# A change to a kernel

A Trainium2 kernel in raw Bass. Each change is traced through the code before it is run; then its result is given, and at the end why.

## The inputs

The reference program's inputs, by name, type and shape:

~~~text
x: float32 [3125, 128]
src: int32 [100000]
dst: int32 [100000]
L0_gnn_Wl0: float32 [128, 256]
L0_gnn_bl0: float32 [256]
L0_gnn_Wr0: float32 [128, 256]
L0_gnn_Wl1: float32 [256, 128]
L0_gnn_bl1: float32 [128]
L0_gnn_Wr1: float32 [256, 128]
L0_gnn_scale0: float32 []
L0_gnn_scale1: float32 []
L1_gnn_in_W: float32 [128, 128]
L1_gnn_in_b: float32 [128]
L1_gnn_dn_W: float32 [3, 128, 128]
L1_gnn_dn_b: float32 [3, 128]
L1_gnn_dn_g: float32 [3, 128]
L1_gnn_dn_beta: float32 [3, 128]
L1_gnn_pool_w: float32 [3, 128]
L1_gnn_bot_W: float32 [128, 128]
L1_gnn_bot_b: float32 [128]
L1_gnn_up_W: float32 [3, 256, 128]
L1_gnn_up_b: float32 [3, 128]
L1_gnn_up_g: float32 [3, 128]
L1_gnn_up_beta: float32 [3, 128]
L1_gnn_out_W: float32 [128, 128]
L1_gnn_out_b: float32 [128]
~~~

## The kernel

This version passes the check below. Parts that the changes do not touch are left out, as marked.

~~~python
from contextlib import ExitStack
import concourse.bass as bass
from concourse import mybir
ALU = mybir.AluOpType
ACT = mybir.ActivationFunctionType
AX = mybir.AxisListType
F32 = mybir.dt.float32
F16 = mybir.dt.float16
BF16 = mybir.dt.bfloat16
FP8 = mybir.dt.float8e4
I32 = mybir.dt.int32
U32 = mybir.dt.uint32
P = 128
NODES, FEAT, EDGES = 3125, 128, 100000
TILES = -(-NODES // P)
TAIL = NODES - (TILES - 1) * P
PAD = TILES * P
BLOCKS = 7
BLOCK = 448
COLS = BLOCKS * BLOCK
assert NODES <= COLS <= PAD
WIN = 8
WINDOWS = COLS // WIN
SLOTS = 384
CHUNKS = SLOTS // P
GRAIN = 32
# ... lines 27 to 35 stand in the diff
SUMS = [("agg", 0), ("agg", 1), ("agg", 2), ("deg", 0), ("agg", 3), ("agg", 4), ("deg", 1), ("agg", 5), ("deg", 2),
        ("agg", 6), ("deg", 3)] + [("agg", u) for u in range(7, 12)]
LEVEL_NODES = (NODES, NODES // 2, NODES // 4, NODES // 8)
CONVS = (("in", 0, 0, 1, None), ("dn", 0, 1, 1, 0), ("dn", 1, 2, 1, 1), ("dn", 2, 3, 1, 2), ("bot", 3, 4, 1, None),
         ("up", 2, 5, 2, 0), ("up", 1, 7, 2, 1), ("up", 0, 9, 2, 2), ("out", 0, 11, 1, None))
W_SLOTS = 12
POOLED = (2, 3, 4)
UNSCALED = (1, 5)
FIRST_UNIT = 3
V_IN_B, V_DN_B, V_DN_G, V_DN_BETA, V_POOL, V_BOT_B, V_UP_B, V_UP_G, V_UP_BETA, V_OUT_B = 0, 1, 4, 7, 10, 13, 14, 17, 20, 23
V_ROWS = 24
UNIT_SCALE = 8192.0
RSQRT_MAGIC = 1597463007.0
GROUPS4 = [(t, min(4, TILES - t)) for t in range(0, TILES, 4)]
# ... lines 50 to 57 left out
def gnn_kernel(nc, a, out):
    with ExitStack() as ctx:
        def sb(name, shape, dt):
            return ctx.enter_context(nc.sbuf_tensor(name, shape, dt))
        def sem(name):
            return ctx.enter_context(nc.semaphore(name))
        def dram(name, shape, dt):
            return nc.dram_tensor(name, shape, dt, kind="Internal").ap()
        last_row = dram("last_row", (EDGES // GRAIN,), F32)
        src_table = dram("src_table", (ROWS, SLOTS), I32)
        dst_table = dram("dst_table", (ROWS, SLOTS), I32)
# ... lines 69 to 71 left out
        adj = sb("adj", [P, TILES * PAD], FP8)
        region1 = sb("region1", [P, 6400], F32)
        region2 = sb("region2", [P, 6400], F32)
        region3 = sb("region3", [P, 6400], F32)
        ident = sb("ident", [P, P], F32)
        iota_lo = sb("iota_lo", [P, P], BF16)
        iota_key = sb("iota_key", [P, KEYS], BF16)
        win_base = sb("win_base", [P, GROUPS], F32)
        scalars = sb("scalars", [P, 2, CHUNKS, PER_IT], F32)
        row_f = sb("row_f", [P, GROUPS], F32)
        row_i = sb("row_i", [P, GROUPS], U32)
        uncovered = sb("uncovered", [P, GROUPS], F32)
        minus15 = sb("minus15", [P, 1], F32)
        excess = sb("excess", [P, WINDOWS // 2], F32)
        parts = sb("parts", [P, 6400], F32)
        nodebuf = sb("nodebuf", [P, PAD], F32)
        weights = sb("weights", [P, W_SLOTS, P], F32)
        scales = sb("scales", [P, 2], F32)
        vec_rows = sb("vec_rows", [V_ROWS, P], F32)
        vecs = sb("vecs", [P, V_ROWS], F32)
        ones = sb("ones", [P, P], F32)
        bounds = sb("bounds", [P, W_SLOTS], F32)
        fit = sb("fit", [P, 9], F32)
        unfit = sb("unfit", [P, 9], F32)
        bn = sb("bn", [P, 8], F32)
# ... lines 97 to 100 left out
        pool_norm = sb("pool_norm", [P, 3], F32)
        steps_iota = sb("steps_iota", [P, 4, FAN], F32)
        search = sb("search", [P, 64], F32)
# ... lines 104 to 125 left out
        h0t, agg0t = region2[:, 0:PAD], region2[:, PAD:2 * PAD]
        parts0 = parts[:, 0:3200].bitcast(F16).rearrange("p (t k f) -> p t k f", t=TILES, k=2)
        parts1 = parts[:, :].bitcast(F16).rearrange("p (t k f) -> p t k f", t=TILES, k=2)
        squares = parts[:, 3200:6400]
        out0 = region1[:, :].rearrange("p (t f) -> p t f", t=TILES)
        h1t = region2[:, :].rearrange("p (m n) -> p m n", m=2)
        agg1t = region1[:, :].rearrange("p (m n) -> p m n", m=2)
        squares1 = parts[:, :].rearrange("p (m n) -> p m n", m=2)
        junk0 = parts[:, 3200:6400].bitcast(BF16).rearrange("p (t f) -> p t f", t=TILES)
        junk1 = region3[:, 0:3200].bitcast(BF16).rearrange("p (t f) -> p t f", t=TILES)
        junk2 = parts[:, 0:1600].bitcast(BF16).rearrange("p (t f) -> p t f", t=TILES)
        proj_tmp = region3[:, 6400 - 512:6400].rearrange("p (r f) -> p r f", r=2)
        out1 = region3[:, 0:PAD]
        nodes_t = region2[:, 0:PAD]
        agg_t = region2[:, PAD:2 * PAD]
        skip_t = region1[:, 0:PAD]
# ... lines 142 to 147 stand in the diff
        last_all = region1[:, 1024:1024 + EDGES // GRAIN]
        compared = region2[:, 0:EDGES // GRAIN]
        edge_src = region2[:, 3200:3200 + GROUPS * SLOTS].bitcast(I32).rearrange("p (g s) -> p g s", g=GROUPS)
        edge_dst = region2[:, 4800:4800 + GROUPS * SLOTS].bitcast(I32).rearrange("p (g s) -> p g s", g=GROUPS)
        work = [region1[:, 4352 + SLOTS * k:4352 + SLOTS * (k + 1)] for k in range(4)]
        lo_rows = region2[:, 0:GROUPS * SLOTS].rearrange("p (g s) -> p g s", g=GROUPS)
        key_rows = region2[:, 1600:1600 + GROUPS * SLOTS].rearrange("p (g s) -> p g s", g=GROUPS)
# ... lines 155 to 163 stand in the diff
        table_in = sem("table_in")
        last_picked = sem("last_picked")
        last_out = sem("last_out")
        last_back = sem("last_back")
        pool_step = sem("pool_step")
        consts_ready = sem("consts_ready")
        rows_known = sem("rows_known")
        gathered = [sem(f"gathered{g}") for g in range(GROUPS)]
        keyed = sem("keyed")
        turned = sem("turned")
        by_edge_ready = sem("by_edge_ready")
        dve_step = sem("dve_step")
        hot_ready = sem("hot_ready")
# ... lines 177 to 182 stand in the diff
        pads_zeroed = sem("pads_zeroed")
        x_in = sem("x_in")
        weights_in = sem("weights_in")
        vec_turned = sem("vec_turned")
        abs_ready = sem("abs_ready")
        bound_ready = sem("bound_ready")
        diag_ready = sem("diag_ready")
        row_ready = sem("row_ready")
# ... lines 191 to 198 left out
        h0t_ready = sem("h0t_ready")
# ... lines 200 to 208 left out
        blocks_out = sem("blocks_out")
        agg_zeroed = sem("agg_zeroed")
        sq_ready = sem("sq_ready")
# ... lines 212 to 238 left out
        weights_fit = sem("weights_fit")
# ... lines 240 to 245 left out
        flag_sums_out = sem("flag_sums_out")
# ... lines 247 to 258 left out
        N_WEIGHTS = 15
        def row_of(vector):
            return vector.rearrange("(o n) -> o n", o=1)
        def load_x(eng, signal):
            whole = (TILES - 1) * P
            eng.dma_start(nodebuf[:, 0:whole].rearrange("p (t f) -> p t f", f=FEAT),
                          a["x"][0:whole, :].rearrange("(t p) f -> p t f", p=P)).then_inc(signal, DMA)
            eng.dma_start(nodebuf[0:TAIL, whole:PAD], a["x"][whole:NODES, :]).then_inc(signal, DMA)
# ... lines 267 to 280 stand in the diff
            loaded = 0
            for i, (kind, level, slot, slots, norm) in enumerate(CONVS):
                if i == 0 or i in POOLED:
                    sp.wait_ge(dkrows_ready, level + 1)
                    sp.dma_start(dk_dram[level], dk_rows).then_inc(dk_out, DMA)
                    sp.wait_ge(dk_out, DMA * (level + 1))
                row = dk_dram[level].rearrange("(v t) p -> v (t p)", v=2)
                if i == 0 or CONVS[i - 1][1] != level:
                    if i == 0:
                        sp.wait_ge(proj_done, 2 * TILES)
                    sp.wait_ge(blocks_out, BLOCKS * (FIRST_UNIT + i))
                    sp.dma_start(d_all, row[0:1, 0:COLS].broadcast_to((P, COLS))).then_inc(db_in, DMA)
                    if level > 0:
                        sp.wait_ge(xt_ready, i)
                        sp.dma_start(k_all, row[1:2, 0:COLS].broadcast_to((P, COLS))).then_inc(kb_in, DMA)
                if kind == "up":
                    sp.wait_ge(xs_out, DMA * 3)
                    sp.wait_ge(hw_ready, len(GROUPS4) * i)
                    sp.dma_start(skip_t, xs_dram[level]).then_inc(xs_in, DMA)
                if i in (1, 2, 3):
                    sp.wait_ge(xt_ready, i + 1)
                    sp.dma_start(xs_dram[level], nodes_t).then_inc(xs_out, DMA)
            sp.wait_ge(final_ready, len(GROUPS4))
# ... lines 304 to 306 left out
            sp.dma_start(out[whole:NODES, :], nodebuf[0:TAIL, whole:PAD]).then_inc(stored, DMA)
            sp.wait_ge(stored, 2 * DMA)
        @block.gpsimd
        def _(pool):
            pool.memset(ident[:], 0.0).then_inc(pool_step, 1)
# ... lines 312 to 320 left out
            pool.memset(minus15[:], -15.0).then_inc(consts_ready, 1)
            pool.memset(ones[:], 1.0).then_inc(consts_ready, 1)
            for n, step in enumerate((4096, 256, 16, 1)):
# ... lines 324 to 327 left out
            pool.memset(adj_words[:, :, COLS // 4:PAD // 4], 0).then_inc(adj_placed, 1)
            pool.wait_ge(rows_known, 1)
            pool.wait_ge(table_in, 4 * DMA)
            for g in range(GROUPS):
                for rows, table in ((edge_src, src_table), (edge_dst, dst_table)):
# ... lines 333 to 343 stand in the diff
                pool.iota(gen_cols, pattern=[[1, COLS]], base=0, channel_multiplier=0,
                          allow_small_or_imprecise_dtypes=True).then_inc(gen_const, 1)
# ... lines 346 to 349 left out
                for ids, edges in ((gen_all_src, a["src"]), (gen_all_dst, a["dst"])):
                    pool.dma_start(ids[0:EP, :], edges.rearrange("(p c) -> p c", p=EP)).then_inc(gen_ids_in, DMA)
                pool.wait_ge(gen_ids_in, 2 * DMA)
                tables = 0
                for n, (what, which) in enumerate(SUMS):
# ... lines 355 to 376 left out
                    def self_loops(t):
                        pool.tensor_scalar(gen_hot, gen_cols, gen_nodes[:, t:t + 1], None, ALU.is_equal).then_inc(gen_hot_ready, 1)
                    self_loops(0)
                    with pool.Fori(0, EC) as c:
                        pool.wait_ge(gen_used, c + (n * GEN_STEPS + 1))
                        pool.wait_ge(flag_ready, 1)
                        pool.tensor_copy(gen_src[0:EP, :], gen_all_src[0:EP, bass.ds(c, 1)]).then_inc(gen_ids_ready, 1)
                        pool.tensor_copy(gen_dst_f[0:EP, :], gen_all_dst[0:EP, bass.ds(c, 1)]).then_inc(gen_ids_ready, 1)
# ... lines 385 to 395 left out
        def _(dve):
            steps = [0]
            def step(ins):
                ins.then_inc(dve_step, 1)
                steps[0] += 1
                dve.wait_ge(dve_step, steps[0])
            def rsqrt(to, of, half):
                v = nc.vector
                step(v.tensor_scalar(half.bitcast(I32), of.bitcast(I32), 1, None, ALU.logical_shift_right))
                step(v.tensor_scalar(to.bitcast(I32), half.bitcast(I32), -1.0, RSQRT_MAGIC, ALU.mult, ALU.add))
                for _ in range(4):
                    step(v.tensor_tensor(half, to, to, ALU.mult))
                    step(v.scalar_tensor_tensor(half, half, -0.5, of, ALU.mult, ALU.mult))
                    step(v.scalar_tensor_tensor(to, half, 1.5, to, ALU.add, ALU.mult))
# ... lines 410 to 415 left out
            def layernorm(src, to, junk, n):
# ... lines 417 to 424 left out
                rsqrt(inv, total, tiny[:, 11, :])
                return nc.vector.scalar_tensor_tensor(tiles(to), tiles(src), 0.0, per_node(inv), ALU.max, ALU.mult)
            def fit_powers(c0, c1, psum_cols):
                bits = bn[:, 0:1] if c1 - c0 == 1 else tiny[:, 10, 0:c1 - c0]
                f, u = fit[:, c0:c1], unfit[:, c0:c1]
                step(nc.vector.tensor_scalar(bits, psum_cols, 2.0 ** -100, None, ALU.max))
# ... lines 431 to 442 stand in the diff
                dve.wait_ge(weights_fit, fitted[0])
            dve.wait_ge(edges_in, DMA)
# ... lines 445 to 450 stand in the diff
            step(nc.vector.tensor_reduce(tiny[:, 2, :], tiles(region3[:, 0:PAD]), AX.X, ALU.add))
            norm0 = tiny[:, 3, :]
# ... lines 453 to 488 stand in the diff
                late, outside = work[2], work[3]
                loc = key_rows[:, g, :]
                nc.vector.tensor_scalar(low, edge_src[:, g, :], P - 1, None, ALU.bitwise_and)
                nc.vector.tensor_scalar(high, edge_src[:, g, :], 7, 3, ALU.logical_shift_right, ALU.logical_shift_left)
                step(nc.vector.tensor_scalar(loc, edge_dst[:, g, :], win_base[:, g:g + 1], None, ALU.subtract))
                nc.vector.tensor_copy(lo_rows[:, g, :], low)
                step(nc.vector.tensor_scalar(late, loc, float(WIN), None, ALU.is_ge))
                step(nc.vector.scalar_tensor_tensor(outside, loc, 0.0, late, ALU.is_lt, ALU.max,
                                                    accum_out=uncovered[:, g:g + 1]))
                step(nc.vector.tensor_tensor(loc, loc, high, ALU.add))
                nc.vector.scalar_tensor_tensor(loc, outside, 4096.0, loc, ALU.mult, ALU.add).then_inc(keyed, 1)
# ... lines 500 to 515 stand in the diff
                if t == 0:
                    diag = adj[:, 0:n * (PAD + P)].rearrange("p (t n) -> p t n", t=n)[:, :, 0:P]
                    one = ident[:, :].rearrange("p (o n) -> p o n", o=1).broadcast_to((P, n, P))
                else:
                    diag, one = adj[:, o:o + P], ident[:]
                nc.vector.tensor_tensor(diag, diag, one, ALU.add, saturate=False).then_inc(adj_ready, 1)
            def degrees(level):
                with dve.If(general > 0):
# ... lines 524 to 527 left out
                    for b in range(BLOCKS):
                        nc.vector.tensor_copy(gen_degrees[:, b * BLOCK:(b + 1) * BLOCK], psum[:, b, 0:BLOCK]).then_inc(gen_degrees_back, 1)
                    dve.wait_ge(gen_degrees_back, (BLOCKS + 1) * (level + 1))
# ... lines 531 to 541 left out
            def blocks_of(unit, b0, b1, take):
                for b in range(b0, b1):
                    if b in (0, 4):
                        dve.wait_ge(agg_half, 2 * unit + (1 if b == 0 else 2))
                    take(b).then_inc(blocks_out, 1)
            def first_agg(to):
                return lambda b: nc.vector.tensor_scalar(to[:, b * BLOCK:(b + 1) * BLOCK], psum[:, b, 0:BLOCK],
                                                         1.0 / UNIT_SCALE, None, ALU.mult)
            def project(layer, n, width, bias, factor, to):
                for t in range(TILES):
# ... lines 552 to 554 left out
                    step(nc.vector.tensor_tensor(tmp, psum[:, t % 4, 256:256 + width], bias[:], ALU.add))
                    nc.vector.scalar_tensor_tensor(to[:, t, :], psum[:, t % 4, 0:width], factor[:, t:t + 1], tmp,
                                                   ALU.mult, ALU.add).then_inc(proj_done, 1)
            def agg_factor(layer, norm):
# ... lines 559 to 561 left out
                inverse_norms(factor, other, total)
                step(nc.vector.tensor_scalar(factor, factor, scales[:, layer:layer + 1], None, ALU.mult))
                step(nc.vector.tensor_tensor(factor, factor, norm, ALU.mult))
# ... lines 565 to 575 stand in the diff
            step(nc.vector.memset(dcol[:, 0, 1, :], 1.0))
            step(nc.vector.memset(dcol[:, 0, 1, TILES - 1:TILES], 0.0))
            step(nc.vector.memset(dcol[0:TAIL, 0, 1, TILES - 1:TILES], 1.0))
# ... lines 579 to 585 stand in the diff
            dve.wait_ge(ss_ready, 1)
            inverse_norms(tiny[:, 5, :], tiny[:, 6, :], tiny[:, 8, :])
# ... lines 588 to 611 left out
            layernorm(out1, out1, region1[:, 0:PAD], 2).then_inc(h2_ready, 1)
            dve.wait_ge(h2_ready, 1)
            degrees(0)
            dve.wait_ge(h2t_ready, len(GROUPS4))
# ... lines 616 to 678 left out
            for i, (kind, level, slot, slots, norm) in enumerate(CONVS):
# ... lines 680 to 703 left out
                dve.wait_ge(blocks_out, BLOCKS * (unit + 1))
# ... lines 705 to 716 left out
                else:
                    g, beta, bias = ((V_DN_G, V_DN_BETA, V_DN_B) if kind == "dn" else (V_UP_G, V_UP_BETA, V_UP_B))
# ... lines 719 to 731 left out
                    rsqrt(gain, inv, half)
# ... lines 733 to 741 left out
            for g, (t0, n) in enumerate(GROUPS4):
                dve.wait_ge(final_turned, g + 1)
                nc.vector.tensor_tensor(nodebuf[:, t0 * P:(t0 + n) * P], nodebuf[:, t0 * P:(t0 + n) * P],
# ... lines 745 to 750 stand in the diff
                act.dma_start(vec_rows[row:row + 3, :], a["L1_gnn_" + name]).then_inc(weights_in, DMA)
            act.dma_start(vec_rows[V_BOT_B:V_BOT_B + 1, :], row_of(a["L1_gnn_bot_b"])).then_inc(weights_in, DMA)
            act.dma_start(vec_rows[V_OUT_B:V_OUT_B + 1, :], row_of(a["L1_gnn_out_b"])).then_inc(weights_in, DMA)
            act.dma_start(weights[:, 0, :], a["L1_gnn_in_W"]).then_inc(weights_in, DMA)
            act.dma_start(weights[:, 1:4, :], a["L1_gnn_dn_W"].rearrange("s k f -> k s f")).then_inc(weights_in, DMA)
# ... lines 756 to 763 stand in the diff
            nc.scalar.activation(region3[:, 0:PAD], nodebuf[:], ACT.Square).then_inc(h0_squared, 1)
            act.wait_ge(scaled0, 1)
            nc.scalar.activation(parts0[:, :, 0, :], tiles(region3[:, PAD:2 * PAD]), ACT.Copy).then_inc(hi0_ready, 1)
# ... lines 767 to 771 left out
            act.dma_start(bias0[:], row_of(a["L0_gnn_bl0"]).broadcast_to((P, 256))).then_inc(w2_ready, DMA)
            act.dma_start(bias1[:], row_of(a["L0_gnn_bl1"]).broadcast_to((P, P))).then_inc(w2_ready, DMA)
            act.dma_start(scales[:, 0:1], row_of(a["L0_gnn_scale0"]).broadcast_to((P, 1))).then_inc(w2_ready, DMA)
            act.dma_start(scales[:, 1:2], row_of(a["L0_gnn_scale1"]).broadcast_to((P, 1))).then_inc(w2_ready, DMA)
            for g in range(GROUPS):
                for k in range(2):
                    act.wait_ge(turned, 2 * g + k + 1)
                    nc.scalar.activation(by_edge[:, k, :, g * P:(g + 1) * P],
                                         psum[:, 2 * (g % 2) + k, 0:CHUNKS * P].rearrange("p (c w) -> p c w", c=CHUNKS),
                                         ACT.Copy).then_inc(by_edge_ready, 1)
# ... lines 782 to 798 stand in the diff
            nc.scalar.activation(squares, agg0t, ACT.Square).then_inc(sq_ready, 1)
            for t in range(TILES):
                act.wait_ge(proj_done, t + 1)
                last = nc.scalar.activation(junk0[:, t, :], out0[:, t, :], ACT.Square, accum_out=tiny[:, 8, t:t + 1])
            last.then_inc(ss_ready, 1)
            act.wait_ge(h1_ready, 1)
            for t in range(TILES):
                last = nc.scalar.activation(junk1[:, t, :], out0[:, t, :], ACT.Square, accum_out=tiny[:, 8, t:t + 1])
            last.then_inc(h1_squared, 1)
# ... lines 808 to 816 left out
            act.wait_ge(blocks_out, 3 * BLOCKS)
# ... lines 818 to 820 left out
            for t in range(TILES):
                act.wait_ge(proj_done, TILES + t + 1)
                last = nc.scalar.activation(junk2[:, t, :], tiles(out1)[:, t, :], ACT.Square, accum_out=tiny[:, 8, t:t + 1])
            last.then_inc(ss_ready, 1)
            act.wait_ge(centered, 2)
            nc.scalar.activation(region1[:, 0:PAD], out1, ACT.Square).then_inc(squared, 1)
# ... lines 827 to 830 left out
            for i, (kind, level, slot, slots, norm) in enumerate(CONVS):
                for t in range(TILES):
                    act.wait_ge(hw_ready, len(GROUPS4) * i + t // 4 + 1)
                    nc.scalar.activation(parts0[:, t, 0, :], psum[:, 4 + t // 4 % 4, (t % 4) * P:(t % 4 + 1) * P], ACT.Copy,
                                         scale=dcol[:, level, 0, t:t + 1]).then_inc(hi_ready, 1)
                if norm is not None:
# ... lines 837 to 839 left out
                    nc.scalar.activation(squares[:, 0:real], agg_t[:, 0:real], ACT.Square, accum_out=bn[:, 5:6]).then_inc(v_squared, 1)
# ... lines 841 to 843 left out
                    beta = (V_DN_BETA if kind == "dn" else V_UP_BETA) + norm
                    nc.scalar.activation(nodes_t[:, 0:real], agg_t[:, 0:real], ACT.Relu, bias=vecs[:, beta:beta + 1],
                                         scale=bn[:, 3:4]).then_inc(relu_done, 1)
        def input_bound(pe, i):
            _, _, slot, slots, _ = CONVS[i]
            for k in range(slots):
                last = pe.matmul(psum[:, 7, 16 + i:17 + i], abs_w[:, slot + k, :], bounds[:, slot + k:slot + k + 1],
                                 start=(k == 0), stop=(k == slots - 1))
            return last
        def fit_row(pe, n):
            pe.wait_ge(diag_ready, n + 1)
            pe.matmul(psum[:, 7, 0:P], ones[:], diag_fit, start=True, stop=True).then_inc(row_ready, 1)
# ... lines 856 to 870 stand in the diff
                    if g >= 2:
                        pe.wait_ge(by_edge_ready, 2 * (g - 2) + k + 1)
                    for c in range(CHUNKS):
                        last = pe.transpose(psum[:, 2 * (g % 2) + k, c * P:(c + 1) * P], rows[:, g, c * P:(c + 1) * P], ident[:])
                    last.then_inc(turned, 1)
            for g, (t0, n) in enumerate(GROUPS4):
                pe.wait_ge(by_edge_ready, 2 * GROUPS)
                if g >= 4:
                    pe.wait_ge(h0t_ready, g - 3)
# ... lines 880 to 893 stand in the diff
                first = n * GEN_STEPS
                def products(lhs, k_rows, begin, end):
                    for k in range(len(lhs)):
                        for b in range(BLOCKS):
                            last = pe.matmul(psum[:, b, 0:BLOCK], lhs[k], gen_hot[0:k_rows, b * BLOCK:(b + 1) * BLOCK],
                                             start=begin and k == 0, stop=end and k == len(lhs) - 1)
                    last.then_inc(gen_used, 1)
                    return last
# ... lines 902 to 910 left out
            def aggregate(unit, weight, ready, first):
                with pe.If(general > 0):
                    pe.wait_ge(blocks_out, BLOCKS * unit) if unit > 0 else None
# ... lines 914 to 917 left out
                    general_sum(SUMS.index(("agg", unit)), lambda t: [weight(t, k) for k in range(2)],
                                [gen_rows[0:EP, k * width + m:k * width + m + P] for k in range(2)])
                    pe.wait_ge(gen_used, (SUMS.index(("agg", unit)) + 1) * GEN_STEPS)
# ... lines 921 to 926 stand in the diff
                        pe.wait_ge(blocks_out, BLOCKS * (unit - 1) + (4 if half == 0 else BLOCKS))
                    for t in range(TILES):
                        if half == 0 and ready is not None:
                            pe.wait_ge(ready, first + t)
                        for k in range(2):
                            for b in range(b0, b1):
                                last = pe.matmul(psum[:, b, 0:BLOCK], weight(t, k),
                                                 adj[:, t * PAD + b * BLOCK:t * PAD + (b + 1) * BLOCK],
                                                 start=(t == 0 and k == 0), stop=(t == TILES - 1 and k == 1))
                    last.then_inc(agg_half, 1)
            def row_norms(pairs):
                for t in range(TILES):
                    for m, sq in enumerate(pairs):
                        last = pe.matmul(psum[:, 7, t:t + 1], sq[:, t * P:(t + 1) * P], ones[:, 0:1],
                                         start=(m == 0), stop=(m == len(pairs) - 1))
                last.then_inc(norm_ready, 1)
            def project(layer, sums, rows, wl, wr, width):
                for t in range(TILES):
# ... lines 945 to 947 left out
                    for col, lhs, w in ((0, sums, wl), (256, rows, wr)):
                        for k in range(len(lhs)):
                            last = pe.matmul(psum[:, t % 4, col:col + width], lhs[k][:, t * P:(t + 1) * P], w[k],
                                             start=(k == 0), stop=(k == len(lhs) - 1))
                    last.then_inc(proj_ready, 1)
            def degree_sums(level):
                pe.wait_ge(kept_ready, level + 1)
                with pe.If(general > 0):
# ... lines 956 to 959 left out
                    general_sum(n, lambda t: [gen_kept[:, t, 0:P]], [gen_rows[0:EP, 0:P]])
                    pe.wait_ge(gen_used, (n + 1) * GEN_STEPS)
                    pe.sem_inc(gen_summed, 1)
                    pe.wait_ge(gen_degrees_back, (BLOCKS + 1) * (level + 1))
                    for t in range(TILES):
                        last = pe.matmul(psum[:, 7, t:t + 1], gen_degrees[0:1, t * P:(t + 1) * P], ones[0:1, 0:1], start=True, stop=True)
                    last.then_inc(deg_ready, 1)
                with pe.Else():
                    for d in range(TILES):
                        for t in range(TILES):
                            last = pe.matmul(psum[:, 7, d:d + 1], adj[:, t * PAD + d * P:t * PAD + (d + 1) * P], kept16[:, t:t + 1],
                                             start=(t == 0), stop=(t == TILES - 1))
                    last.then_inc(deg_ready, 1)
# ... lines 973 to 989 stand in the diff
                if g >= 4:
                    pe.wait_ge(h1t_ready, g - 3)
                for m in range(2):
                    for t in range(t0, t0 + n):
                        last = pe.transpose(psum[:, g % 4, (m * n + t - t0) * P:(m * n + t - t0 + 1) * P],
                                            out0[:, t, m * P:(m + 1) * P], ident[:])
                last.then_inc(h1_turned, 1)
# ... lines 997 to 1005 left out
            for g, (t0, n) in enumerate(GROUPS4):
                if g >= 4:
                    pe.wait_ge(h2t_ready, g - 3)
                for t in range(t0, t0 + n):
                    last = pe.transpose(psum[:, g % 4, (t - t0) * P:(t - t0 + 1) * P], out1[:, t * P:(t + 1) * P], ident[:])
                last.then_inc(h2_turned, 1)
# ... lines 1012 to 1014 left out
            for i, (kind, level, slot, slots, norm) in enumerate(CONVS):
                if i == 0:
                    pe.wait_ge(h2t_ready, len(GROUPS4))
                else:
                    pe.wait_ge(xt_ready, i)
                if i in POOLED:
# ... lines 1021 to 1023 left out
                    last.then_inc(score_ready, 1)
                    for _, steps in key_steps(level - 1):
                        for n in [FAN] * len(steps) + [1]:
                            totals += 1
                            pe.wait_ge(totals_in, totals)
                            pe.matmul(psum[:, 7, 0:n], ones[:], search[:, 16:16 + n], start=True, stop=True).then_inc(totals_out, 1)
# ... lines 1030 to 1073 left out
~~~

## The check

Each version is built for the chip and then run in the instruction-level simulator with its race detector on. The run must end, and the outputs must be finite and agree with the reference within bounds. A version can fail by a data race, a semaphore race, a deadlock, NaN or inf, wrong values, a read of memory that it has not written, or a refusal by the build. The simulator fills memory that was never written with NaN and refuses most reads of bytes that still belong to an earlier tile.

## Change 1, to the kernel above

~~~diff
--- before.py
+++ after.py
@@ -27,9 +27,12 @@
 ROWS = (EDGES - SLOTS) // GRAIN + 1
 GROUPS = 4
 KEYS = TILES * WIN
-PER_IT = 8
+PER_IT = 28
 ITS = WINDOWS // PER_IT
+PAIRS = PER_IT // 2
+STAGE = 7
 RING = 4
+POOL_CHUNKS = 1
 EP, EC = 125, 800
 DMA = 16
 GEN_STEPS = EC + TILES
@@ -142,6 +145,7 @@
         d_all = region1[:, PAD:PAD + COLS]
         k_all = region3[:, 0:COLS]
         abs_w = parts[:, 3200:3200 + W_SLOTS * P].rearrange("p (s f) -> p s f", s=W_SLOTS)
+        diag_fits = region1[:, 4800:4800 + 7 * P].rearrange("p (n f) -> p n f", n=7)
         diag_fit = parts[:, 4800:4800 + P]
         dst_in = region1[0:EP, 0:EC].bitcast(I32)
         last_in = region1[0:EP, EC:EC + EC // GRAIN]
@@ -155,9 +159,9 @@
         by_edge = region1[:, 0:2 * CHUNKS * 512].rearrange("p (k c w) -> p k c w", k=2, c=CHUNKS)
         hot_lo = region3[:, 0:RING * CHUNKS * 64].bitcast(BF16).rearrange("p (r c n) -> p r c n", r=RING, c=CHUNKS)
         hot_key = region3[:, 768:768 + RING * CHUNKS * 100].bitcast(BF16).rearrange("p (r c n) -> p r c n", r=RING, c=CHUNKS)
-        stage = region3[:, 2048:2048 + 4 * 100].bitcast(FP8).rearrange("p (b t n) -> p b t n", b=4, t=TILES)
-        stage_words = region3[:, 2048:2048 + 4 * 100].bitcast(U32).rearrange("p (b t n) -> p b t n", b=4, t=TILES)
-        relu_out = region3[:, 2560:2560 + 4 * 200].bitcast(BF16).rearrange("p (b n) -> p b n", b=4)
+        stage = region3[:, 2048:2048 + 1400].bitcast(FP8).rearrange("p (s t n) -> p s t n", s=2, t=TILES)
+        stage_words = region3[:, 2048:2048 + 1400].bitcast(U32).rearrange("p (s t n) -> p s t n", s=2, t=TILES)
+        relu_out = region2[:, 3200:3200 + STAGE * 200].bitcast(BF16).rearrange("p (b n) -> p b n", b=STAGE)
         adj_words = adj[:, :].bitcast(U32).rearrange("p (t n) -> p t n", t=TILES)
         psum = ctx.enter_context(nc.psum_tensor("psum", [P, 8, 512], F32))
         edges_in = sem("edges_in")
@@ -177,6 +181,7 @@
         window_done = sem("window_done")
         bank_free = sem("bank_free")
         stage_free = sem("stage_free")
+        pool_hot = sem("pool_hot")
         adj_placed = sem("adj_placed")
         adj_ready = sem("adj_ready")
         scalars_ready = sem("scalars_ready")
@@ -267,14 +272,14 @@
         @block.sync
         def _(sp):
             sp.dma_start(dst_in, a["dst"].rearrange("(p c) -> p c", p=EP)).then_inc(edges_in, DMA)
+            sp.wait_ge(last_picked, 1)
+            sp.dma_start(last_row.rearrange("(p c) -> p c", p=EP), last_in).then_inc(last_out, DMA)
+            sp.wait_ge(last_out, DMA)
+            sp.dma_start(last_all, last_row.rearrange("(o c) -> o c", o=1).broadcast_to((P, EDGES // GRAIN))).then_inc(last_back, DMA)
             for table, edges in ((src_table, a["src"]), (dst_table, a["dst"])):
                 for r0, r1 in ((0, ROWS // 16 * 16), (ROWS // 16 * 16, ROWS)):
                     rows = bass.AP(edges.tensor, r0 * GRAIN, [[GRAIN, r1 - r0], [1, SLOTS]])
                     sp.dma_start(table[r0:r1, :], rows).then_inc(table_in, DMA)
-            sp.wait_ge(last_picked, 1)
-            sp.dma_start(last_row.rearrange("(p c) -> p c", p=EP), last_in).then_inc(last_out, DMA)
-            sp.wait_ge(last_out, DMA)
-            sp.dma_start(last_all, last_row.rearrange("(o c) -> o c", o=1).broadcast_to((P, EDGES // GRAIN))).then_inc(last_back, DMA)
             sp.wait_ge(parts0_ready, 1)
             sp.wait_ge(h0t_ready, len(GROUPS4))
             load_x(sp, x_again)
@@ -333,11 +338,19 @@
                     pool.indirect_dma_start(out=rows[:, g, :], out_offset=None, in_=table,
                                             in_offset=bass.IndirectOffsetOnAxis(ap=row_i[:, g:g + 1], axis=0)
                                             ).then_inc(gathered[g], DMA)
-            pool.sem_inc(stage_free, 4)
+            pool.sem_inc(stage_free, 2)
+            pool.sem_inc(pool_hot, 1)
+            pool.wait_ge(by_edge_ready, 2 * GROUPS)
             with pool.Fori(0, ITS) as it:
-                for b in range(4):
-                    pool.wait_ge(bank_free, 4 * it + (4 + b + 1))
-                    pool.tensor_copy(adj_words[:, :, bass.ds(16 * it + 4 * b, 4)], stage_words[:, b]).then_inc(stage_free, 1)
+                for w in range(PER_IT):
+                    pool.wait_ge(window_done, it * PER_IT + (w + 1))
+                    for c in range(POOL_CHUNKS):
+                        last = pool.tensor_scalar(hot_lo[:, w % RING, c, :], iota_lo[:], by_edge[:, 0, c, bass.ds(it * PER_IT + w, 1)], None, ALU.is_equal)
+                    last.then_inc(pool_hot, 1)
+                    if w in (2 * STAGE + 3, PER_IT - 1):
+                        k = 0 if w < PER_IT - 1 else 1
+                        pool.wait_ge(bank_free, it * PAIRS + (STAGE + STAGE * (k + 1)))
+                        pool.tensor_copy(adj_words[:, :, bass.ds(it * (2 * PER_IT) + k * PER_IT, PER_IT)], stage_words[:, k]).then_inc(stage_free, 1)
             pool.wait_ge(flag_ready, 1)
             general = pool.value_load(flag[0:1, 0:1], min_val=0, max_val=1)
             with pool.If(general > 0):
@@ -431,12 +444,11 @@
                 step(nc.vector.tensor_scalar(bits.bitcast(I32), bits.bitcast(I32), 0x7F800000, None, ALU.bitwise_and))
                 step(nc.vector.tensor_scalar(f.bitcast(I32), bits.bitcast(I32), -1.0, float(268 << 23), ALU.mult, ALU.add))
                 step(nc.vector.tensor_scalar(u.bitcast(I32), f.bitcast(I32), -1.0, float(254 << 23), ALU.mult, ALU.add))
-            fitted = [0]
             def fit_weights(i):
                 _, _, slot, slots, _ = CONVS[i]
                 fitted[0] += 1
                 nc.vector.tensor_scalar(diag_fit, ident[:], fit[:, i:i + 1], None, ALU.mult).then_inc(diag_ready, 1)
-                dve.wait_ge(row_ready, fitted[0])
+                dve.wait_ge(row_ready, fitted[0] - len(fixed) + 1)
                 w = weights[:, slot:slot + slots, :]
                 row = psum[:, 7:8, 0:P].broadcast_to((P, slots, P))
                 nc.vector.tensor_tensor(w, w, row, ALU.mult).then_inc(weights_fit, 1)
@@ -445,6 +457,11 @@
             nc.vector.tensor_copy(last_in, dst_in.rearrange("p (c k) -> p c k", k=GRAIN)[:, :, GRAIN - 1]).then_inc(last_picked, 1)
             nc.vector.memset(nodebuf[:, PAD - P:PAD], 0.0).then_inc(pads_zeroed, 1)
             dve.wait_ge(consts_ready, 11)
+            dve.wait_ge(last_back, DMA)
+            for g in range(GROUPS):
+                step(nc.vector.tensor_scalar(compared, last_all, win_base[:, g:g + 1], 0.0, ALU.is_lt, ALU.add,
+                                             accum_out=row_f[:, g:g + 1]))
+            nc.vector.tensor_scalar(row_i[:], row_f[:], float(ROWS - 1), None, ALU.min).then_inc(rows_known, 1)
             dve.wait_ge(x_in, 2 * DMA)
             layernorm(nodebuf[:], nodebuf[:], region3[:, 0:PAD], 1).then_inc(h0_ready, 1)
             dve.wait_ge(h0_squared, 1)
@@ -453,36 +470,9 @@
             inverse_norms(tiny[:, 4, :], norm0, tiny[:, 2, :])
             step(nc.vector.tensor_scalar(tiny[:, 4, :], tiny[:, 4, :], UNIT_SCALE, None, ALU.mult))
             nc.vector.tensor_tensor(tiles(region3[:, PAD:2 * PAD]), tiles(nodebuf[:]), per_node(tiny[:, 4, :]), ALU.mult).then_inc(scaled0, 1)
-            dve.wait_ge(vec_turned, 1)
-            step(nc.vector.tensor_copy(vecs[:], psum[:, 7, 0:V_ROWS]))
-            step(nc.vector.tensor_tensor(search[:, 0:3], vecs[:, V_POOL:V_POOL + 3], vecs[:, V_POOL:V_POOL + 3], ALU.mult))
-            magnitude = search[:, 16:16 + V_ROWS]
-            step(nc.vector.tensor_scalar(magnitude.bitcast(I32), vecs[:].bitcast(I32), 0x7FFFFFFF, None, ALU.bitwise_and))
-            step(nc.vector.memset(bounds[:], 1.0))
-            step(nc.vector.memset(bounds[:, 0:1], 11.4))
-            for slot, g, beta in [(2 + k, V_DN_G + k, V_DN_BETA + k) for k in range(3)] + \
-                                 [(6 + 2 * k, V_DN_G + 2 - k, V_DN_BETA + 2 - k) for k in range(3)] + \
-                                 [(7 + 2 * k, V_UP_G + k, V_UP_BETA + k) for k in range(2)] + [(11, V_UP_G + 2, V_UP_BETA + 2)]:
-                step(nc.vector.scalar_tensor_tensor(bounds[:, slot:slot + 1], magnitude[:, g:g + 1], 56.0, magnitude[:, beta:beta + 1],
-                                                    ALU.mult, ALU.add))
-            dve.wait_ge(weights_in, N_WEIGHTS * DMA)
-            nc.vector.tensor_scalar(abs_w.bitcast(I32), weights[:].bitcast(I32), 0x7FFFFFFF, None, ALU.bitwise_and).then_inc(abs_ready, 1)
-            dve.wait_ge(bound_ready, 1)
-            step(nc.vector.tensor_scalar(pool_norm[:], psum[:, 7, 32:35], 1e-30, None, ALU.max))
-            step(nc.vector.tensor_copy(search[:, 4:7], pool_norm[:]))
-            rsqrt(pool_norm[:], search[:, 4:7], search[:, 8:11])
-            fit_powers(0, 9, psum[:, 7, 16:25])
-            for i in range(len(CONVS)):
-                if i not in UNSCALED:
-                    fit_weights(i)
             dve.wait_ge(hi0_ready, 1)
             nc.vector.tensor_tensor(parts0[:, :, 1, :], tiles(region3[:, PAD:2 * PAD]), parts0[:, :, 0, :], ALU.subtract).then_inc(parts0_ready, 1)
             dve.wait_ge(parts0_ready, 1)
-            dve.wait_ge(last_back, DMA)
-            for g in range(GROUPS):
-                step(nc.vector.tensor_scalar(compared, last_all, win_base[:, g:g + 1], 0.0, ALU.is_lt, ALU.add,
-                                             accum_out=row_f[:, g:g + 1]))
-            nc.vector.tensor_scalar(row_i[:], row_f[:], float(ROWS - 1), None, ALU.min).then_inc(rows_known, 1)
             for g in range(GROUPS):
                 dve.wait_ge(gathered[g], 2 * DMA)
                 low, high = work[0].bitcast(I32), work[1].bitcast(I32)
@@ -500,16 +490,17 @@
             dve.wait_ge(by_edge_ready, 2 * GROUPS)
             dve.sem_inc(hot_ready, 1)
             with dve.Fori(0, ITS) as it:
-                dve.wait_ge(hot_ready, 8 * it + 1)
-                nc.vector.tensor_copy(scalars[:], by_edge[:, :, :, bass.ds(8 * it, 8)]).then_inc(scalars_ready, 1)
+                dve.wait_ge(hot_ready, it * PER_IT + 1)
+                nc.vector.tensor_copy(scalars[:], by_edge[:, :, :, bass.ds(PER_IT * it, PER_IT)]).then_inc(scalars_ready, 1)
                 dve.wait_ge(scalars_ready, it + 1)
                 for w in range(PER_IT):
-                    dve.wait_ge(window_done, 8 * it + (w + 1))
+                    dve.wait_ge(window_done, it * PER_IT + (w + 1))
                     for c in range(CHUNKS):
-                        nc.vector.tensor_scalar(hot_lo[:, w % RING, c, :], iota_lo[:], scalars[:, 0, c, w:w + 1], None, ALU.is_equal)
+                        if c >= POOL_CHUNKS:
+                            nc.vector.tensor_scalar(hot_lo[:, w % RING, c, :], iota_lo[:], scalars[:, 0, c, w:w + 1], None, ALU.is_equal)
                         last = nc.vector.tensor_scalar(hot_key[:, w % RING, c, :], iota_key[:], scalars[:, 1, c, w:w + 1], None, ALU.is_equal)
                     last.then_inc(hot_ready, 1)
-            dve.wait_ge(stage_free, 4 + 4 * ITS)
+            dve.wait_ge(stage_free, 2 + 2 * ITS)
             for t in range(0, TILES, TILES - 1):
                 n = TILES - 1 if t == 0 else 1
                 o = t * (PAD + P)
@@ -565,11 +556,11 @@
                 return factor
             dve.wait_ge(adj_ready, 2)
             step(nc.vector.tensor_reduce(search[:, 16:17], uncovered[:], AX.X, ALU.add))
-            dve.wait_ge(bank_free, 4 + 4 * ITS)
+            dve.wait_ge(bank_free, STAGE + PAIRS * ITS)
             nc.vector.tensor_reduce(search[:, 17:18], excess[:], AX.X, ALU.add).then_inc(flag_sums_in, 1)
             dve.wait_ge(flag_sums_out, 1)
-            step(nc.vector.tensor_scalar(search[:, 18:19], psum[:, 7, 0:1], float(GROUPS * P * SLOTS - EDGES), None, ALU.not_equal))
-            step(nc.vector.tensor_scalar(search[:, 19:20], psum[:, 7, 1:2], 0.0, None, ALU.is_gt))
+            step(nc.vector.tensor_scalar(search[:, 18:19], psum[:, 7, 480:481], float(GROUPS * P * SLOTS - EDGES), None, ALU.not_equal))
+            step(nc.vector.tensor_scalar(search[:, 19:20], psum[:, 7, 481:482], 0.0, None, ALU.is_gt))
             nc.vector.tensor_tensor(flag[:], search[:, 18:19], search[:, 19:20], ALU.max).then_inc(flag_ready, 1)
             dve.wait_ge(flag_ready, 1)
             general = dve.value_load(flag[0:1, 0:1], min_val=0, max_val=1)
@@ -579,7 +570,37 @@
             nc.vector.tensor_copy(kept16[:], dcol[:, 0, 1, :]).then_inc(kept_ready, 1)
             dve.wait_ge(kept_ready, 1)
             nc.vector.memset(agg0t[:, COLS:PAD], 0.0).then_inc(agg_zeroed, 1)
-            blocks_of(0, 0, BLOCKS, first_agg(agg0t))
+            dve.wait_ge(vec_turned, 1)
+            step(nc.vector.tensor_copy(vecs[:], psum[:, 7, 0:V_ROWS]))
+            step(nc.vector.tensor_tensor(search[:, 0:3], vecs[:, V_POOL:V_POOL + 3], vecs[:, V_POOL:V_POOL + 3], ALU.mult))
+            magnitude = search[:, 16:16 + V_ROWS]
+            step(nc.vector.tensor_scalar(magnitude.bitcast(I32), vecs[:].bitcast(I32), 0x7FFFFFFF, None, ALU.bitwise_and))
+            step(nc.vector.memset(bounds[:], 1.0))
+            step(nc.vector.memset(bounds[:, 0:1], 11.4))
+            for slot, g, beta in [(2 + k, V_DN_G + k, V_DN_BETA + k) for k in range(3)] + \
+                                 [(6 + 2 * k, V_DN_G + 2 - k, V_DN_BETA + 2 - k) for k in range(3)] + \
+                                 [(7 + 2 * k, V_UP_G + k, V_UP_BETA + k) for k in range(2)] + [(11, V_UP_G + 2, V_UP_BETA + 2)]:
+                step(nc.vector.scalar_tensor_tensor(bounds[:, slot:slot + 1], magnitude[:, g:g + 1], 56.0, magnitude[:, beta:beta + 1],
+                                                    ALU.mult, ALU.add))
+            dve.wait_ge(weights_in, N_WEIGHTS * DMA)
+            nc.vector.tensor_scalar(abs_w.bitcast(I32), weights[:].bitcast(I32), 0x7FFFFFFF, None, ALU.bitwise_and).then_inc(abs_ready, 1)
+            blocks_of(0, 0, 4, first_agg(agg0t))
+            dve.wait_ge(bound_ready, 1)
+            step(nc.vector.tensor_scalar(pool_norm[:], psum[:, 7, 32:35], 1e-30, None, ALU.max))
+            step(nc.vector.tensor_copy(search[:, 4:7], pool_norm[:]))
+            rsqrt(pool_norm[:], search[:, 4:7], search[:, 8:11])
+            fit_powers(0, 9, psum[:, 7, 16:25])
+            fixed = [i for i in range(len(CONVS)) if i not in UNSCALED]
+            for n, i in enumerate(fixed):
+                nc.vector.tensor_scalar(diag_fits[:, n, :], ident[:], fit[:, i:i + 1], None, ALU.mult).then_inc(diag_ready, 1)
+            blocks_of(0, 4, BLOCKS, first_agg(agg0t))
+            dve.wait_ge(row_ready, 1)
+            for n, i in enumerate(fixed):
+                _, _, slot, slots, _ = CONVS[i]
+                w = weights[:, slot:slot + slots, :]
+                row = psum[:, n // 4:n // 4 + 1, n % 4 * P:(n % 4 + 1) * P].broadcast_to((P, slots, P))
+                nc.vector.tensor_tensor(w, w, row, ALU.mult).then_inc(weights_fit, 1)
+            fitted = [len(fixed)]
             dve.wait_ge(w2_ready, 8 * DMA)
             factor = agg_factor(0, norm0)
             project(0, 0, 256, bias0, factor, out0)
@@ -745,6 +766,8 @@
                                         psum[:, g, 0:n * P], ALU.add).then_inc(final_ready, 1)
         @block.scalar
         def _(act):
+            act.wait_ge(pads_zeroed, 1)
+            load_x(act, x_in)
             act.dma_start(vec_rows[V_IN_B:V_IN_B + 1, :], row_of(a["L1_gnn_in_b"])).then_inc(weights_in, DMA)
             for row, name in ((V_DN_B, "dn_b"), (V_DN_G, "dn_g"), (V_DN_BETA, "dn_beta"), (V_POOL, "pool_w"),
                               (V_UP_B, "up_b"), (V_UP_G, "up_g"), (V_UP_BETA, "up_beta")):
@@ -756,8 +779,6 @@
             act.dma_start(weights[:, 4, :], a["L1_gnn_bot_W"]).then_inc(weights_in, DMA)
             act.dma_start(weights[:, 5:11, :], a["L1_gnn_up_W"].rearrange("s (h k) f -> k (s h) f", h=2)).then_inc(weights_in, DMA)
             act.dma_start(weights[:, 11, :], a["L1_gnn_out_W"]).then_inc(weights_in, DMA)
-            act.wait_ge(pads_zeroed, 1)
-            load_x(act, x_in)
             act.wait_ge(centered, 1)
             nc.scalar.activation(region3[:, 0:PAD], nodebuf[:], ACT.Square).then_inc(squared, 1)
             act.wait_ge(h0_ready, 1)
@@ -782,17 +803,19 @@
             for g, (t0, n) in enumerate(GROUPS4):
                 act.wait_ge(h0_turned, g + 1)
                 nc.scalar.activation(h0t[:, t0 * P:(t0 + n) * P], psum[:, g % 4, 0:n * P], ACT.Copy).then_inc(h0t_ready, 1)
-            act.sem_inc(bank_free, 4)
+            act.sem_inc(bank_free, STAGE)
             act.wait_ge(consts_ready, 5)
             with act.Fori(0, ITS) as it:
-                for b in range(4):
-                    act.wait_ge(window_done, 8 * it + (RING + 2 * b + 2))
-                    act.wait_ge(stage_free, 4 * it + (b + 1))
-                    act.wait_ge(bank_free, 4 * it + (b + 1))
-                    nc.scalar.activation(relu_out[:, b], psum[:, 4 + b, 0:2 * KEYS], ACT.Relu, bias=minus15[:],
-                                         accum_out=excess[:, bass.ds(4 * it + b, 1)])
-                    nc.scalar.activation(stage[:, b].rearrange("p t (w j) -> p w t j", w=2),
-                                         psum[:, 4 + b, 0:2 * KEYS].rearrange("p (w t j) -> p w t j", w=2, t=TILES),
+                for b in range(PAIRS):
+                    act.wait_ge(window_done, it * PER_IT + (RING + 2 * b + 2))
+                    if b % STAGE == 0:
+                        act.wait_ge(stage_free, 2 * it + (b // STAGE + 1))
+                    act.wait_ge(bank_free, it * PAIRS + (b + 1))
+                    nc.scalar.activation(relu_out[:, b % STAGE], psum[:, b % STAGE, 0:2 * KEYS], ACT.Relu, bias=minus15[:],
+                                         accum_out=excess[:, bass.ds(it * PAIRS + b, 1)])
+                    at = 2 * WIN * (b % STAGE)
+                    nc.scalar.activation(stage[:, b // STAGE, :, at:at + 2 * WIN].rearrange("p t (w j) -> p w t j", w=2),
+                                         psum[:, b % STAGE, 0:2 * KEYS].rearrange("p (w t j) -> p w t j", w=2, t=TILES),
                                          ACT.Copy, saturate=False).then_inc(bank_free, 1)
             act.wait_ge(blocks_out, BLOCKS)
             act.wait_ge(agg_zeroed, 1)
@@ -856,15 +879,6 @@
         @block.tensor
         def _(pe):
             pe.wait_ge(consts_ready, 11)
-            pe.wait_ge(weights_in, N_WEIGHTS * DMA)
-            pe.transpose(psum[:, 7, 0:V_ROWS], vec_rows[:], ident[0:V_ROWS, 0:V_ROWS]).then_inc(vec_turned, 1)
-            pe.wait_ge(abs_ready, 1)
-            pe.matmul(psum[:, 7, 32:35], ones[:], search[:, 0:3], start=True, stop=True)
-            for i in range(len(CONVS)):
-                bound = input_bound(pe, i)
-            bound.then_inc(bound_ready, 1)
-            for n, i in enumerate(i for i in range(len(CONVS)) if i not in UNSCALED):
-                fit_row(pe, n)
             for g in range(GROUPS):
                 pe.wait_ge(keyed, g + 1)
                 for k, rows in enumerate((lo_rows, key_rows)):
@@ -880,14 +894,17 @@
                 for t in range(t0, t0 + n):
                     last = pe.transpose(psum[:, g % 4, (t - t0) * P:(t - t0 + 1) * P], nodebuf[:, t * P:(t + 1) * P], ident[:])
                 last.then_inc(h0_turned, 1)
+            pe.wait_ge(h0t_ready, len(GROUPS4))
             pe.sem_inc(window_done, RING)
             with pe.Fori(0, ITS) as it:
                 for w in range(PER_IT):
-                    pe.wait_ge(hot_ready, 8 * it + (w + 2))
+                    pe.wait_ge(hot_ready, it * PER_IT + (w + 2))
+                    pe.wait_ge(pool_hot, it * PER_IT + (w + 2))
+                    b = w // 2 % STAGE
                     if w % 2 == 0:
-                        pe.wait_ge(bank_free, 4 * it + (w // 2 + 1))
+                        pe.wait_ge(bank_free, it * PAIRS + (w // 2 + 1))
                     for c in range(CHUNKS):
-                        last = pe.matmul(psum[:, 4 + w // 2, (w % 2) * KEYS:(w % 2 + 1) * KEYS], hot_lo[:, w % RING, c, :],
+                        last = pe.matmul(psum[:, b, (w % 2) * KEYS:(w % 2 + 1) * KEYS], hot_lo[:, w % RING, c, :],
                                          hot_key[:, w % RING, c, :], start=(c == 0), stop=(c == CHUNKS - 1))
                     last.then_inc(window_done, 1)
             def general_sum(n, weight, rows):
@@ -921,6 +938,12 @@
                     pe.sem_inc(agg_half, 2)
                 with pe.Else():
                     fast_aggregate(unit, weight, ready, first)
+            def bound_all():
+                pe.wait_ge(abs_ready, 1)
+                pe.matmul(psum[:, 7, 32:35], ones[:], search[:, 0:3], start=True, stop=True)
+                for i in range(len(CONVS)):
+                    bound = input_bound(pe, i)
+                bound.then_inc(bound_ready, 1)
             def fast_aggregate(unit, weight, ready, first):
                 for half, (b0, b1) in enumerate(((0, 4), (4, BLOCKS))):
                     if unit > 0:
@@ -973,17 +996,27 @@
             def turn_degrees(level):
                 pe.wait_ge(dk_ready, level + 1)
                 pe.transpose(psum[0:2 * TILES, 7, P:2 * P], dcol[:, level].rearrange("p v t -> p (v t)"), ident[:]).then_inc(dk_turned, 1)
+            pe.wait_ge(weights_in, N_WEIGHTS * DMA)
+            pe.transpose(psum[:, 7, 0:V_ROWS], vec_rows[:], ident[0:V_ROWS, 0:V_ROWS]).then_inc(vec_turned, 1)
             pe.wait_ge(flag_sums_in, 1)
-            pe.matmul(psum[:, 7, 0:2], ones[:], search[:, 16:18], start=True, stop=True).then_inc(flag_sums_out, 1)
+            pe.matmul(psum[:, 7, 480:482], ones[:], search[:, 16:18], start=True, stop=True).then_inc(flag_sums_out, 1)
             pe.wait_ge(flag_ready, 1)
             general = pe.value_load(flag[0:1, 0:1], min_val=0, max_val=1)
             pe.wait_ge(adj_ready, 2)
             pe.wait_ge(parts0_ready, 1)
+            bound_all()
             aggregate(0, lambda t, k: parts0[:, t, k, :], None, 0)
+            fixed = len(CONVS) - len(UNSCALED)
+            pe.wait_ge(blocks_out, 4)
+            pe.wait_ge(diag_ready, fixed)
+            for n in range(fixed):
+                last = pe.matmul(psum[:, n // 4, n % 4 * P:(n % 4 + 1) * P], ones[:], diag_fits[:, n, :], start=True, stop=True)
+            last.then_inc(row_ready, 1)
             pe.wait_ge(sq_ready, 1)
             row_norms([squares])
             pe.wait_ge(blocks_out, BLOCKS)
             pe.wait_ge(w2_ready, 8 * DMA)
+            pe.wait_ge(weights_fit, fixed)
             project(0, [agg0t], [h0t], [wl0[:]], [wr0[:]], 256)
             pe.wait_ge(h1_ready, 1)
             for g, (t0, n) in enumerate(GROUPS2):
~~~

### Trace

1. Hunks in order.
   - Constants: PER_IT 8→28, so ITS = 14; PAIRS 14, STAGE 7, POOL_CHUNKS 1.
   - `diag_fits`: region1 4800:5696.
   - `stage` grows to 1400 words at region3 2048; `relu_out` moves to region2 3200:4600.
   - New semaphore `pool_hot`.
   - SP sends the last-edge row before the tables.
   - Pool builds chunk 0 of `hot_lo` and copies two halves of `stage` per trip.
   - DVE: row search moves before x; weight fitting moves after the flag, in a batch. Waits in `fit_weights` change.
   - Flag sums move to PSUM bank 7, columns 480:482.
   - ACT loads x first; its loop uses banks 0 to 6.
   - PE: window loop on banks 0 to 6; vector transpose, bounds and row matmuls move later.

2. Shapes. WINDOWS = 392 = 14·28. `stage` is 5600 bytes, or 2·25·112, and 112 = 7 pairs · 16. `stage_words` has 28 words per half. `adj_words` offset is 56·it + 28·k, ending at 13·56 + 28 + 28 = 784 = COLS/4. `excess` index ends at 13·14 + 13 = 195 of 196. One `relu_out` slot is 400 bf16 = 200 words. All counts match.

3. Does a ring slot of `hot_lo` get rewritten early? PE seeds `window_done` with 4. Window 4 on Pool or DVE waits for 5, meaning window 0's matmuls are done. In trip 1, w = 0 waits 29 = 4 + windows 0 to 24, and slot 0 last served window 24. The last wait is 392. 28 is a multiple of 4, so slots stay aligned. Pool writes c = 0 and DVE c = 1, 2: disjoint bytes. PE waits both `hot_ready` and `pool_hot` at 28·it + w + 2; both are seeded with 1, so each count covers window w.

4. Does `scalars` get overwritten while read? DVE waits `hot_ready` ≥ 28·it + 1, which is all earlier windows' last instruction. Pool does not read `scalars`; it reads `by_edge` after `pool.wait_ge(by_edge_ready, 2 * GROUPS)`. That closes the read.

5. PSUM banks. `bank_free` is seeded with 7. Pair 7 goes to bank 0 and waits for 8, that is pair 0 evacuated. Trip 1 pair 0 (global 14) waits for 15 = 7 + pairs 0 to 7, and bank 0 last held pair 7. ACT's wait `RING + 2 * b + 2` is 6 for pair 0, windows 0 and 1 complete. Could the loop hit a bank still held by the h0 transposes in 0 to 3? `pe.wait_ge(h0t_ready, len(GROUPS4))` stands before the seed.

6. Stage halves. Seed 2. ACT at b = 0 waits 2·it + 1, at b = 7 waits 2·it + 2. In trip 1 that is 3 and 4: copies 0 and 1 of trip 0. Pool copies k = 0 at w = 17 after `bank_free` 14·it + 14 (pairs 0 to 6) and k = 1 at w = 27 after 14·it + 21 (pairs to 13).

7. Deadlock there? At w = 27 Pool has already incremented `pool_hot` for w = 27, so PE can finish pair 13; ACT's b = 7 to 13 in trip 1 needs `stage_free` 4, given at the end of trip 0. At w = 17 only windows to 13 are needed. The final DVE waits, 2 + 28 = 30 and 7 + 196 = 203, are both reached.

8. Overlaps of new buffers. `stage` reaches region3 3448, into the scaled nodes at 3200. Their last reader is DVE's subtract, before `parts0_ready`, `keyed` and hence every window. `relu_out` covers `edge_src` at 3200:4736; its DVE reads precede `keyed`, then `turned`, `by_edge_ready` and the windows. h0t ends at 3200. DVE later writes `agg0t` only after `bank_free` 203, so after ACT's last Relu. `diag_fits` overlaps `work`, dead by then; `out0` overwrites it only after PE's `row_ready`.

9. Moved row search. `compared` (region2 0:3125) and `last_all` (region1 1024:4149) are free at the start. Gathers fill region2 from 3200 during the layernorm, whose printed arguments are nodebuf and region3. `consts_ready` 11 and `last_back` precede it; SP sends `last_in` after `last_picked`. Loading x early is behind `pads_zeroed`, so the tail memset and DMA stay ordered.

10. Bank 7. PE transposes vectors to 0:24 and writes flag sums to 480:482. The latter's start flag clears bits over the bank, not data, as the Trainium skill's PSUM page states, so the vectors survive. Does DVE read bank 7 while PE writes it? DVE reads 480/481 while PE waits for `flag_ready`; reads the vectors while PE waits for `abs_ready` in `bound_all`; reads 16:35 after `bound_ready` while PE works on 0 to 6. `row_norms` needs `diag_ready` first, issued after those reads.

11. Row batch. PE waits `blocks_out` 4 and writes banks 0 and 1 while DVE takes blocks from 4 to 6: different banks. DVE reads them after `row_ready` 1; `project` on banks 0 to 3 waits `weights_fit` 7. `fixed` is 9 − 2 = 7, defined in both functions before use. In a later `fit_weights`, `fitted` is 8 and the `row_ready` wait is 8 − 7 + 1 = 2: one batch increment plus one. `diag_ready` has 7 already and the next makes 8; the later `fit_row` calls are among omitted lines.

12. Cycle between DVE and PE? DVE issues `abs_ready`, then needs `agg_half` 1; PE runs `bound_all`, then aggregates unit 0 without a `blocks_out` wait in the fast branch. DVE finishes four blocks, bounds, diagonals, then the other three. PE needs only four and the diagonals. No cycle.

13. `abs_w` at parts 3200:4736 against `squares`: ACT waits `blocks_out` 7, which follows DVE's `bound_ready` wait, so PE has read `abs_w`. `search` 16:40 is rewritten only after `flag_sums_out`. Region locations of the general path are among omitted lines.

14. New operand on Pool: `by_edge[:, 0, c, bass.ds(it * PER_IT + w, 1)]` as a [P, 1] fp32 scalar at a register offset, in SBUF, with bf16 in and out. No PSUM is touched. Elsewhere a `scalars` copy precedes such use, which raises the question of whether a pointer scalar may be register-addressed. The Trainium skill does not say. Nothing printed refuses it, and ACT's `accum_out=excess[:, bass.ds(...)]` already uses a dynamic [P, 1] operand, though as an output.

15. Space: only `scalars` grows, by 480 bytes; the total cannot be formed. `by_edge` is overwritten by `out0` only after `stage_free` 30, past Pool's last read.

16. Every printed ring and moved read closes. The riskiest access is Pool's write of `hot_lo` chunk 0 beside DVE, closed by `pe.wait_ge(pool_hot, it * PER_IT + (w + 2))` and the `window_done` wait. The residual risk is a build refusal over the dynamic scalar, or a clash in omitted lines. The forecast is a pass.

Verdict before the run: it passes the check (chance of passing: 76 in 100).

### Result

The version passed the check.

## Why change 1 passed

A near version failed with a data race:

~~~text
RaceCondition: Single-core race (core 0)
WRITE(parts) without proper synchronization with prior op READ(parts) which is PE instruction #1591, but this WRITE is only synchronized with PE instructions through #1590.
Prior Instruction I-6999 :  PE Matmult wait:S[diag_ready]>=7 out=[dt.float32@psum_set:[[4096, 128], [1, 128]]] in=[dt.float32@parts_set+4800:[[6400, 128], [1, 128]], dt.float32@ones_set:[[128, 128], [1, 128]]] start_tensor_calc=True stop_tensor_calc=True tile_size=(128, 128) tile_position=(0, 0) 
[cut]
~~~

From that version to this one (the hunks that bear on the fault; 7 others are left out):

~~~diff
--- before.py
+++ after.py
@@ -147,5 +146,5 @@
         k_all = region3[:, 0:COLS]
         abs_w = parts[:, 3200:3200 + W_SLOTS * P].rearrange("p (s f) -> p s f", s=W_SLOTS)
-        diag_fits = parts[:, 4800:4800 + 7 * P].rearrange("p (n f) -> p n f", n=7)
+        diag_fits = region1[:, 4800:4800 + 7 * P].rearrange("p (n f) -> p n f", n=7)
         diag_fit = parts[:, 4800:4800 + P]
         dst_in = region1[0:EP, 0:EC].bitcast(I32)
~~~

The easiest place to break was the storage of `diag_fits`. The batched row matmuls on PE start after `pe.wait_ge(blocks_out, 4)` and `pe.wait_ge(diag_ready, fixed)`. ACT's `squares`, which is `parts[:, 3200:6400]`, starts after `act.wait_ge(blocks_out, BLOCKS)` and `agg_zeroed`. DVE supplies blocks 4 to 6 without waiting for the row matmuls, so nothing orders them before `squares`.

The near version held `diag_fits` at `parts` 4800:5696, inside `squares`. Its message names the reader: a PE matmul on `parts_set+4800` waiting for `diag_ready` >= 7, instruction #1591, while the write is ordered with PE only through #1590. The writer is cut off; it is likely the `squares` activation, and #1590 likely the last aggregation matmul.

Here `diag_fits` is `region1[:, 4800:4800 + 7 * P]`. Its next printed writer is DVE's `project` into `out0`, behind `dve.wait_ge(row_ready, 1)`. The old `work` users there are DVE instructions before `keyed`. In the kernel before the change, `diag_fit` lay in `parts` safely because `fit_weights` waited for `row_ready` before DVE went on to the unit 0 blocks.

The rule comes from the code and the message: bytes that one engine reads may be rewritten by another engine only after a wait that covers their last read.

The trace in hindsight. Step 8 decided it: `diag_fits` overlaps dead `work`, and `out0` follows `row_ready`. Step 13 paired `squares` with `abs_w` but did not say that ACT's wait leaves the row matmuls uncovered; step 16 called Pool's `hot_lo` write the riskiest, while the near run broke at `diag_fits`. The recounted values hold: 29, 15, 21, 30, 203, 784 and 480 bytes. The result settles step 14's doubt for the build and the simulator: the register-addressed [P, 1] scalar on Pool is accepted; on a chip it is not run. Steps 11 and 13 leave the later `fit_row` calls and the general path's regions to left-out lines.

To carry over. When a serial write-read handshake is batched so that another engine may run ahead, list every view that overlaps the batch buffer and check that the next writer's wait covers the batch's last read, not merely an earlier instruction on the reading engine.
